# A change to a kernel

A Trainium2 kernel in raw Bass for eight cores. Each change is traced through the code before it is run; then its result is given, and at the end why.

## The inputs

From the reference program:

~~~python
kernel_name = 'mk_seq_preln_d1_jaxref_2048_bbcdf7'
def setup_inputs(seed: int = 0):
    np.random.seed(seed)
    _w = jnp.asarray
    def _L0_attn_setup():
        import jax, jax.numpy as jnp
        import numpy as np
        N_HEAD = 16
        N_KV_HEAD = 4
        HEAD_DIM = 128
        N_EMBD = 2048
        ROPE_BASE = 100000.0
        EPS = 1e-06
        MASK_VAL = -10000.0
        def _rope_tables(t, dtype):
            half = HEAD_DIM // 2
            inv_freq = 1.0 / ROPE_BASE ** (jnp.arange(half, dtype=jnp.float32) / half)
            freqs = jnp.arange(t, dtype=jnp.float32)[:, None] * inv_freq[None, :]
            return (jnp.cos(freqs).astype(dtype), jnp.sin(freqs).astype(dtype))
        def _apply_rope(x, cos, sin):
            x1, x2 = jnp.split(x, 2, axis=-1)
            c = cos[None, :, None, :]
            s = sin[None, :, None, :]
            return jnp.concatenate([x1 * c + x2 * s, -x1 * s + x2 * c], axis=-1)
        def _rms_norm(x):
            return x * jax.lax.rsqrt(jnp.mean(jnp.square(x), axis=-1, keepdims=True) + EPS)
        key = jax.random.key(seed)
        ks = jax.random.split(key, 5)
        b, t = (2, 2048)
        std = 0.02
        return {'x': jax.random.normal(ks[0], (b, t, N_EMBD), dtype=jnp.float32), 'wq': jax.random.normal(ks[1], (N_EMBD, N_HEAD * HEAD_DIM), dtype=jnp.float32) * std, 'wk': jax.random.normal(ks[2], (N_EMBD, N_KV_HEAD * HEAD_DIM), dtype=jnp.float32) * std, 'wv': jax.random.normal(ks[3], (N_EMBD, N_KV_HEAD * HEAD_DIM), dtype=jnp.float32) * std, 'wo': jax.random.normal(ks[4], (N_EMBD, N_EMBD), dtype=jnp.float32) * std}
    _L0_attn_in = _L0_attn_setup()
    def _L0_ffn_setup():
        import jax, jax.numpy as jnp
        import numpy as np
        DIM_IN = 2048
        DIM_HIDDEN = 8192
        key = jax.random.key(seed)
        k_x, k_g, k_u, k_d = jax.random.split(key, 4)
        s_in = 1.0 / np.sqrt(DIM_IN)
        s_hid = 1.0 / np.sqrt(DIM_HIDDEN)
        x = jax.random.normal(k_x, (4, 2048, DIM_IN), dtype=jnp.float32)
        w_gate = jax.random.uniform(k_g, (DIM_HIDDEN, DIM_IN), jnp.float32, -s_in, s_in)
        w_up = jax.random.uniform(k_u, (DIM_HIDDEN, DIM_IN), jnp.float32, -s_in, s_in)
        w_down = jax.random.uniform(k_d, (DIM_IN, DIM_HIDDEN), jnp.float32, -s_hid, s_hid)
        return {'x': x, 'w_gate': w_gate, 'w_up': w_up, 'w_down': w_down}
    _L0_ffn_in = _L0_ffn_setup()
    _d = {
        "L0_attn_x": _L0_attn_in["x"],
        "L0_attn_wq": _L0_attn_in["wq"],
        "L0_attn_wk": _L0_attn_in["wk"],
        "L0_attn_wv": _L0_attn_in["wv"],
        "L0_attn_wo": _L0_attn_in["wo"],
        "L0_ffn_w_gate": _L0_ffn_in["w_gate"],
        "L0_ffn_w_up": _L0_ffn_in["w_up"],
        "L0_ffn_w_down": _L0_ffn_in["w_down"],
    }
    _x0 = _d["L0_attn_x"]
    _d["L0_attn_x"] = jax.random.normal(jax.random.fold_in(jax.random.key(seed), 1), (4, 4096, 2048), dtype=_x0.dtype)
    del _x0
    return _d
~~~

## The kernel

This version passes the check below. Parts that the changes do not touch are left out, as marked.

~~~python
import numpy as np
import ml_dtypes
from contextlib import ExitStack
from collections import namedtuple
import concourse.bass as bass
import concourse.mybir as mybir
from concourse.bass_utils import run_bass_kernel_spmd
F32 = mybir.dt.float32
BF16 = mybir.dt.bfloat16
AF = mybir.ActivationFunctionType
ALU = mybir.AluOpType
BF = ml_dtypes.bfloat16
EPS_LN = 1e-5
EPS_RMS = 1e-6
ROPE_BASE = 100000.0
SCALE = float(np.float32(1.0) / np.sqrt(np.float32(128.0)))
B, T, D, NH, NKV, DH = 4, 4096, 2048, 16, 4, 8192
NS = 4
DK = D // 128
HC = DH // 128
NCORE = 2 * B
RING = 6
LEAD = 3
NPROB = 6
# ... lines 25 to 36 left out
def host_inputs(x, wq, wk, wv, wo, wg, wu, wd):
# ... lines 38 to 54 left out
        "eps": np.tile(np.array([[EPS_LN, EPS_RMS, 1.0] + [0.0] * 5], np.float32), (128, 1)),
# ... lines 56 to 62 left out
    for c in range(NCORE):
# ... lines 64 to 69 left out
        m["xo"] = np.ascontiguousarray(
            xT[:, own_tokens(ct)].reshape(DK, 128, NS, 512).transpose(2, 0, 1, 3))
        co, si = cosT[:, order], sinT[:, order]
        m["cs"] = np.ascontiguousarray(
# ... lines 74 to 86 stand in the diff
Unit = namedtuple("Unit", "u kind g a half bank prev num piece")
# ... lines 88 to 94 stand in the diff
        self.units = []
        self.pieces = []
# ... lines 97 to 100 left out
        self.k_of_pair = {}
        self.k_of_step = {}
        self.make_units()
# ... lines 104 to 119 stand in the diff
            num[s] += 1
            if piece is not None:
                self.piece_end[piece] = u
            return u
        def piece(name, i):
            self.pieces.append((name, i))
            self.piece_end.append(None)
            return len(self.pieces) - 1
# ... lines 128 to 159 stand in the diff
            self.q_unit[1, h] = unit("Q", 1, h, 0, w)
            self.q_pair[0, h] = self.q_pair[1, h] = pair("Q01", 0, h)
        self.window_end = [len(self.units)]
# ... lines 163 to 168 stand in the diff
            for h in range(NH):
                self.q_unit[j + 1, h] = unit("Q", j + 1, h, 0, piece("q", h))
# ... lines 171 to 206 left out
    def add(self, *it):
        self.items.append(it)
    def push(self, due, key, fn):
        self.pending.append((due, key, fn))
    def flush(self):
        again = True
        while again:
            again = False
            for i, (due, key, fn) in enumerate(self.pending):
                if due <= self.t:
                    del self.pending[i]
                    fn()
                    again = True
                    break
# ... lines 221 to 227 left out
    def dma(self, ready, us):
        self.td = max(self.td, ready) + us
        return self.td + 2.0
    def act(self, ready, us):
        self.ta = max(self.ta, ready) + us
        return self.ta
    def dve(self, ready, us):
        self.tv = max(self.tv, ready) + us
        return self.tv
# ... lines 237 to 239 left out
    def load_piece(self):
        w = self.loaded
        self.loaded += 1
        self.add("LW", w)
        self.pool(0, 1.0)
        self.at_piece[w] = self.dma(self.t, 4.8)
    def load_x(self, g):
        def one(dk):
            def fn():
                self.add("LX", g, dk)
                self.pool(0, 1.0)
                self.at_x[g] = self.dma(self.t, 2.4)
            return fn
        for dk in range(DK):
# ... lines 254 to 256 left out
        self.at_v[g] = self.dma(self.t, 19.0)
# ... lines 258 to 278 left out
    def force_pair(self, p):
        for q in range(self.pairs_done, p + 1):
            self.force(("sq", q))
            self.force(("rs", q))
            self.force(("rm", q))
    def unit_ready(self, u):
        un = self.units[u]
# ... lines 286 to 290 left out
        if un.kind == "X":
            r = max(r, self.at_x.get(un.g, 1e9))
            if any(k[:2] == ("lx", un.g) for _, k, _ in self.pending):
# ... lines 294 to 300 stand in the diff
        if un.kind == "O":
            r = max(r, self.at_y.get(un.g, 1e9))
        return r
    def before_unit(self, u):
        un = self.units[u]
# ... lines 306 to 308 left out
        if un.kind in "KQV":
# ... lines 310 to 317 left out
    def after_unit(self, u):
        un = self.units[u]
        t = self.t
        if un.kind == "X":
            if un.half == 0 and un.a == 0:
# ... lines 323 to 333 stand in the diff
                self.force_pair(p - 2)
            self.add("ROPE", u)
            self.free[u] = self.dve(t, 2.0)
            self.add("ADD", u)
            due = self.pool(self.tv, 1.2)
            if un.num % 2:
# ... lines 340 to 345 stand in the diff
                if un.g == 1:
                    for o in range(NOP):
                        self.add("OLD", o)
# ... lines 349 to 354 stand in the diff
            self.add("OST", u)
            if un.num + NOP < NS * DK:
                self.add("OLD", un.num + NOP)
        while self.loaded < len(self.pieces) and self.piece_end[self.loaded - RING] <= u:
            self.load_piece()
        if un.kind == "Q" and un.a == NH - 1 and un.g in (0, 2, 3):
            self.load_x({0: 2, 2: 3, 3: 4}[un.g])
        if un.kind == "O" and un.a == DK - 1 and un.g < 2:
            self.load_v(un.g + 2)
    def group_stats(self, g):
        t0 = self.ta
        if g == 4:
# ... lines 367 to 370 left out
            def one(dk):
                def fn():
                    self.add("LN", dk)
                    self.dve(0, 2.3)
                    if dk == DK - 1:
                        for i in range(2 * NRAW):
                            self.add("FP", i)
                return fn
# ... lines 379 to 385 stand in the diff
        self.at_r[g] = self.act(self.tv, 2.3)
# ... lines 387 to 396 left out
        for dk in range(DK):
            self.push(t0 + gap * dk, ("cn", g, dk), cn(dk))
    def fill(self, nmm, forced):
        done = 0
        while done < nmm and self.pos < self.limit:
            u = self.pos
            un = self.units[u]
            if self.mm == 0:
                if forced:
                    self.before_unit(u)
                r = self.unit_ready(u)
                if r > self.t:
                    if not forced:
                        return done
                    if r < 1e8:
                        self.t = r
                self.before_unit(u)
            lo = self.mm
            hi = DK if un.kind == "C" else min(DK, lo + min(nmm - done, 8))
            if un.kind == "X" and un.a == 1:
                for i in range(self.xsq, min(DK, hi + 2)):
                    self.add("XSQ", u, i)
                    self.act(0, 0.55)
                    self.xsq = i + 1
            self.add("MM", u, lo, hi)
            self.t += (hi - lo) * (0.03 if un.kind == "C" else MMT)
            done += hi - lo
            self.mm = hi
            if hi == DK:
                self.mm = 0
                self.xsq = 0
                self.pos += 1
                self.after_unit(u)
            self.flush()
        return done
# ... lines 432 to 487 left out
    def run(self):
# ... lines 489 to 492 left out
        self.pos = self.mm = self.xsq = 0
        self.loaded = 0
        self.at_piece, self.at_x, self.at_c, self.at_v, self.at_y, self.at_p = {}, {}, {}, {}, {}, {}
# ... lines 496 to 525 stand in the diff
        n0 = len(self.steps)
        ends = [sum(1 for s in self.steps if s.j <= j) for j in range(NS)]
# ... lines 528 to 551 left out
        for dk in range(DK):
# ... lines 553 to 570 left out
def A(t, off, dims):
    return bass.AP(t, off, [list(d) for d in dims])
class Chain:
    def __init__(self, sem):
        self.sem = sem
        self.n = 0
    def mark(self, instr):
        instr.then_inc(self.sem, 1)
        self.n += 1
def build_program():
    plan = Plan()
    units, steps, pairs, batches = plan.units, plan.steps, plan.pairs, plan.batches
    nc = bass.Bass("TRN2", target_bir_lowering=False)
    dram = {}
    for name, shape, dt in [
        ("xg", [NS, DK, 128, 1024], F32), ("xo", [NS, DK, 128, 512], F32),
        ("wq", [NH, 128, 2048], F32), ("wk", [NKV, 128, 2048], F32),
        ("wv", [128, DK * 512], F32), ("wo", [DK, 128, 2048], F32),
# ... lines 589 to 595 stand in the diff
    scr_o1 = nc.dram_tensor("scr_o1", [NS, DK, 128, 512], F32, kind="Internal").ap()
    scr_xn = nc.dram_tensor("scr_xn", [128, DK, 1024], BF16, kind="Internal").ap()
    es = ExitStack()
    def sem(name):
        return es.enter_context(nc.semaphore(name))
    place = [16512]
    def sb(name, ncol, dt=F32, at=None):
        off = place[0] if at is None else at
        t = nc.alloc_sbuf_tensor_at(name, [128, ncol], dt, offset=off)
        if at is None:
# ... lines 606 to 620 stand in the diff
        gated = sb("gated", HC * 1024, BF16, kv_at)
# ... lines 622 to 625 left out
        xb = sb("xb", DK * 1024, BF16, kv_at + 32768)
        qy_at = place[0]
        qy2 = sb("qy2", 2 * 8192, BF16)
        qy = [qy2[:, 0:8192], qy2[:, 8192:16384]]
        ring = [sb(f"ring{i}", 2048, BF16) for i in range(RING)]
        probs = [sb(f"probs{i}", 1024, BF16) for i in range(NPROB)]
        tail_at = place[0]
        t1 = [sb("t1a", 1024), sb("t1b", 1024)]
        t2 = [sb("t2a", 512), sb("t2b", 512)]
        sq = sb("sq", 2048, BF16)
        rinv = sb("rinv", 1024)
        cc = sb("cc", 1024)
        ss = sb("ss", 1024)
        hi = sb("hi", 512, BF16)
        lo = sb("lo", 512, BF16)
        yc = sb("yc", 512)
# ... lines 642 to 645 left out
        cco, sso = op[2], op[3]
        xgs = [xa, xb, xa, xa, xa]
# ... lines 648 to 663 left out
        ps = es.enter_context(nc.psum_tensor("ps", [128, 4096], F32))
        def bank(i, n=1):
            return ps[:, i * 512:(i + n) * 512]
        psY, psR = 4, 5
        d_con = sem("d_con")
# ... lines 669 to 674 stand in the diff
        d_os = [sem(f"d_os{i}") for i in range(NOP)]
# ... lines 676 to 678 left out
        t_un = sem("t_un")
        t_sc = sem("t_sc")
# ... lines 681 to 683 left out
        t_xc = sem("t_xc")
        a_ex = sem("a_ex")
        a_sq = sem("a_sq")
        a_xs = sem("a_xs")
        a_ri = sem("a_ri")
        a_xe = sem("a_xe")
        a_ce = sem("a_ce")
        a_vv = sem("a_vv")
# ... lines 692 to 699 left out
        v_rp = sem("v_rp")
        v_rm = sem("v_rm")
        v_oa = sem("v_oa")
        v_cn = sem("v_cn")
        v_ln = sem("v_ln")
        v_var = sem("v_var")
# ... lines 706 to 715 stand in the diff
        seen = 0
        for un in units:
# ... lines 718 to 748 left out
        def token_sums(e, q):
            blk2 = [[DK * 1024, 128], [8192, 2], [1024, 2], [1, 512]]
            at = 2 * q * 1024
            e.tensor_tensor(A(xt, 4096 + 2 * q * 512, [[12288, 128], [4096, 2], [512, 2], [1, 512]]),
                            A(xa, at, blk2), A(xa, at + 512, blk2), ALU.add)
            one = [[DK * 1024, 128], [1024, 2], [1, 512]]
            v_chain.mark(e.tensor_tensor(A(xt, 2 * q * 512, [[12288, 128], [512, 2], [1, 512]]),
                                         A(xa, at, one), A(xa, at + 8192 + 512, one), ALU.add))
            e.wait_ge(v_ch, v_chain.n)
            mid = A(xa, at + 512, [[DK * 1024, 128], [7680, 2], [1024, 2], [1, 512]])
            e.tensor_tensor(mid, mid, A(xa, at + 8704, [[DK * 1024, 128], [-8704, 2], [1024, 2], [1, 512]]),
                            ALU.subtract).then_inc(v_xt, 1)
        t_p = sem("t_p")
        def own(t, off, width):
            return A(t, off, [[width, 128], [128, 8], [1, 64]])
# ... lines 764 to 774 stand in the diff
                if un.kind == "K":
# ... lines 776 to 784 left out
            xnum = {u: i for i, u in enumerate(xx_units)}
            for it in plan.items:
                if it[0] == "MM":
                    un, first, end = units[it[1]], it[2], it[3]
                    if first == 0:
                        if un.prev is not None:
                            pv = units[un.prev]
                            e.wait_ge(copied[pv.kind], pv.num + 1)
                        if un.piece is not None:
# ... lines 794 to 804 stand in the diff
                            e.wait_ge(a_st, un.g + 1)
                            for m in range(8):
                                lhsT, rhs = part(un, m)
                                mm = e.matmul(ps[:, un.bank * 512 + m:un.bank * 512 + m + 1], lhsT, rhs,
                                              start=True, stop=True)
# ... lines 810 to 838 stand in the diff
                        b0 = (k % 2) * 1024 + c
                        kh = (st.h // 4) * 1024 + m * 128
                        mm = e.matmul(ps[:, b0:b0 + n], kT[g][:, kh:kh + 128],
                                      qy[st.j % 2][:, st.h * 512 + q0:st.h * 512 + q0 + n],
                                      start=True, stop=True)
# ... lines 844 to 851 stand in the diff
                    for i in range(2):
                        s = (p % 2) * 1024 + i * 512
                        mm = e.matmul(ps[:, (k % 2) * 1024 + i * 512:(k % 2) * 1024 + i * 512 + 512],
                                      ones, sq[:, s:s + 512], start=True, stop=True)
                    mm.then_inc(t_sc, 1)
                elif it[0] == "PV":
# ... lines 858 to 860 left out
                    else:
                        e.wait_ge(a_ex, plan.k_of_step[st.n] + 1)
                    if st.first:
# ... lines 864 to 869 stand in the diff
                        mm = e.matmul(ps[:, psY * 512 + q0:psY * 512 + q0 + n],
# ... lines 871 to 873 left out
                    mm.then_inc(t_pv, 1)
                elif it[0] == "SUM":
# ... lines 876 to 881 stand in the diff
                            lhs, pr[:, c:c + n], start=start, stop=stop)
                    if bt[0].masked:
# ... lines 884 to 889 left out
                        for i, (qd, pr, (_, c, q0, n, _m)) in enumerate(parts):
                            mm = quarter(qd, ones32, pr, c, q0, n,
# ... lines 892 to 905 left out
        def attention_scalar(e):
            ch = a_chain
            e.wait_ge(d_con, 32)
            nxs = 0
            for it in plan.items:
                if it[0] == "EXP":
# ... lines 912 to 915 left out
                    e.activation(probs[st.n % NPROB][:, 0:st.ncol],
                                 ps[:, (k % 2) * 1024:(k % 2) * 1024 + st.ncol],
                                 AF.Exp, scale=SCALE).then_inc(a_ex, 1)
                elif it[0] == "SQ":
                    p = it[1]
                    e.wait_ge(p_ad, 2 * p + 2)
# ... lines 922 to 928 stand in the diff
                    k, p = it[1], it[2]
                    e.wait_ge(t_sc, k + 1)
                    if p:
                        e.wait_ge(v_rm, p)
                    e.activation(rinv[:, :], ps[:, (k % 2) * 1024:(k % 2) * 1024 + 1024], AF.Ln,
                                 bias=eps_rms, scale=1.0 / 128.0).then_inc(a_ex, 1)
                    e.wait_ge(a_ex, k + 1)
                    e.activation(rinv[:, :], rinv[:, :], AF.Exp, scale=-0.5).then_inc(a_ri, 1)
                elif it[0] == "XSQ":
# ... lines 938 to 948 stand in the diff
                            for q in range(4):
                                e.wait_ge(d_x[un.g][q], 64 * x_turn[un.g])
                            e.wait_ge(t_un, xx_units[i - 1] + 1)
                            if all_pairs_before[un.u]:
                                e.wait_ge(t_sc, plan.k_of_pair[all_pairs_before[un.u] - 1] + 1)
                        if dk >= 4:
                            e.wait_ge(t_xc, 15 * i + dk - 3)
                        s = dk % 4
                    off = dk * 1024 + un.half * 512
# ... lines 958 to 972 stand in the diff
                    e.activation(rcol[:, un.g * 8:un.g * 8 + 8], bank(un.bank)[:, 0:8],
                                 AF.Copy).then_inc(a_ce, 1)
                elif it[0] == "RST":
# ... lines 976 to 978 left out
                    e.wait_ge(a_sl, ch.n)
                    e.activation(t1[1][:, :], t1[1][:, :], AF.Exp, scale=-0.5).then_inc(a_st, 1)
# ... lines 981 to 997 left out
        def attention_vector(e):
# ... lines 999 to 1001 left out
            for it in plan.items:
# ... lines 1003 to 1030 left out
                elif it[0] == "ROPE":
                    un = units[it[1]]
                    p, half = un.num // 2, un.num % 2
                    ta, tb = t1[p % 2], t2[half]
# ... lines 1035 to 1038 left out
                    elif un.g == 0:
                        c0, s0 = cco[:, :], sso[:, :]
                    else:
# ... lines 1042 to 1047 stand in the diff
                        e.wait_ge(p_ad, un.num - 1)
                    b0 = un.bank * 512
# ... lines 1050 to 1065 left out
                elif it[0] == "RM":
# ... lines 1067 to 1074 left out
                    elif pa.kind == "Q01":
                        e.wait_ge(t_un, plan.group_end["V", 1] + 1)
                        dst = A(qy2, pa.a * 512, [[2 * 8192, 128], [8192, 2], [1, 512]])
                        src = A(t1[pa.p % 2], 0, [[1024, 128], [512, 2], [1, 512]])
                        mul = A(rinv, 0, [[1024, 128], [512, 2], [1, 512]])
                    else:
                        e.wait_ge(t_un, plan.group_end["V", pa.g] + 1)
                        dst = qy[pa.g % 2][:, pa.a * 512:pa.a * 512 + 1024]
                        src, mul = t1[pa.p % 2][:, :], rinv[:, :]
                    tt(dst, src, mul, ALU.mult).then_inc(v_rm, 1)
                elif it[0] == "OADD":
                    un = units[it[1]]
                    i = un.num % NOP
                    e.wait_ge(t_un, un.u + 1)
                    e.wait_ge(d_ol[i], 16 * (un.num // NOP + 1))
# ... lines 1090 to 1099 stand in the diff
                    if g:
                        e.wait_ge(v_rm, all_pairs_before[xx_units[2 * g]])
                    ch.mark(tt(rinv[:, :], t1[0][:, :], t1[0][:, :], ALU.mult))
                    e.wait_ge(v_ch, ch.n)
                    tt(t1[1][:, :], t1[1][:, :], rinv[:, :], ALU.subtract).then_inc(v_var, 1)
                elif it[0] == "TAB":
                    g = it[1]
# ... lines 1107 to 1122 stand in the diff
                        e.wait_ge(a_st, 5)
# ... lines 1124 to 1127 left out
                    e.wait_ge(v_ch, ch.n)
                    tt(x, rinv[:, :], t1[1][:, :], ALU.mult).then_inc(v_ln, 1)
# ... lines 1130 to 1136 left out
        def attention_gpsimd(e):
            for it in plan.items:
                if it[0] == "LX":
# ... lines 1140 to 1142 left out
                    if g == 3 and dk == 0:
                        e.wait_ge(t_un, plan.q_unit[2, NH - 1] + 1)
                    if g == 4:
                        if dk == 0:
                            e.wait_ge(t_un, plan.q_unit[3, NH - 1] + 1)
                            for i in range(NOP):
                                e.wait_ge(d_os[i], 16 * (2 * DK // NOP))
                        src = A(scr_o1.tensor, dk * 128 * 512,
                                [[512, 128], [DK * 128 * 512, 2], [1, 512]])
# ... lines 1152 to 1159 stand in the diff
                    if w >= RING:
                        e.wait_ge(t_un, plan.piece_end[w - RING] + 1)
                    src = dram["wk"] if name == "k" else dram["wq"] if name == "q" else dram["wo"]
                    e.dma_start(out=ring[w % RING][:, :], in_=src[i, :, :]).then_inc(d_w[w % RING], 16)
                elif it[0] == "LV":
                    g = it[1]
                    if g:
                        e.wait_ge(t_un, plan.group_end["O", g - 2] + 1)
# ... lines 1168 to 1181 left out
        def attention_sync(e):
            e.dma_start(out=cb[:, :], in_=dram["cb"][:, :]).then_inc(d_con, 16)
            e.dma_start(out=eps[:, :], in_=dram["eps"][:, :]).then_inc(d_con, 16)
            for it in plan.items:
                if it[0] == "CS":
                    g = it[1]
# ... lines 1188 to 1193 stand in the diff
                    o = it[1]
                    i = o % NOP
                    if o < NOP:
                        e.wait_ge(v_rp, plan.rope_before[2])
                    else:
                        e.wait_ge(d_os[i], 16 * (o // NOP))
                    e.dma_start(out=op[i][:, :], in_=dram["xo"][o // DK, o % DK, :, :]).then_inc(d_ol[i], 16)
# ... lines 1201 to 1603 left out
~~~

## The check

Each version is built for the chip and then run in the instruction-level simulator with its race detector on. The run must end, and the outputs must be finite and agree with the reference within bounds. A version can fail by a data race, a semaphore race, a deadlock, NaN or inf, wrong values, a read of memory that it has not written, or a refusal by the build. The simulator fills memory that was never written with NaN and refuses most reads of bytes that still belong to an earlier tile. The race detector takes semaphore waits and drains, with what follows from them, as order. Queue order serves between TensorE's matmuls and transposes, except in the row-tile case below; on another engine it does not order a compute instruction's write after an earlier compute instruction's read, whatever the distance. It also counts as data races, when nothing orders them, two engines on one PSUM bank and 32-partition quadrant, reads included; two matmuls from different row tiles of one tiling mode into one bank and quadrant; and two Pool instructions in which different Q7 cores both read or both write the same 16 partitions, the cores being counted from each operand's start partition. A wait on an engine's compute instruction covers its earlier compute instructions. Most reads of SBUF or PSUM bytes last written under another tensor's name are refused, padding included.

## Change 1, to the kernel above

~~~diff
--- before.py
+++ after.py
@@ -74,13 +74,14 @@
             np.concatenate([co, co], 0).reshape(128, NS, 1024).transpose(1, 0, 2))
         m["sn"] = np.ascontiguousarray(
             np.concatenate([-si, si], 0).reshape(128, NS, 1024).transpose(1, 0, 2))
-        cb = np.zeros((128, 384), BF)
+        cb = np.zeros((128, 512), BF)
         cb[:, 0:128] = 1.0
         cb[0:128:32, 128:256] = 1.0
         p = np.arange(64)[:, None]
         q = np.arange(64)[None, :]
         cb[0:64, 256:320] = (p <= q)
         cb[64:128, 256:320] = (p < q) if ct == 0 else (p <= q)
+        cb[:, 384:512] = 1.0 / D
         m["cb"] = cb
         maps.append(m)
     return maps
@@ -88,7 +89,7 @@
 Step = namedtuple("Step", "n j h hd tiles ncol masked first final batch mnum")
 Pair = namedtuple("Pair", "p kind g a")
 MMT = 0.2157
-COPY_SEM = {"X": "xe", "C": "ce", "K": "rp", "Q": "rp", "V": "vv", "O": "oa"}
+COPY_SEM = {"A": "cw", "X": "xe", "C": "ce", "K": "rp", "Q": "rp", "V": "vv", "O": "oa"}
 class Plan:
     def __init__(self):
         self.items = []
@@ -104,16 +105,20 @@
         self.make_steps()
         self.run()
     def make_units(self):
-        num = {"xe": 0, "ce": 0, "rp": 0, "vv": 0, "oa": 0}
+        num = {"cw": 0, "xe": 0, "ce": 0, "rp": 0, "vv": 0, "oa": 0}
         at_bank = {}
         self.group_end = {}
+        self.turn = 0
         self.q_unit = {}
         self.q_pair = {}
         self.k_pair = {}
+        self.c_unit = {}
+        self.v_unit = {}
         def unit(kind, g, a, half, piece=None, bank=None):
             u = len(self.units)
             if bank is None:
-                bank = 6 + u % 2
+                bank = 6 + self.turn % 2
+                self.turn += 1
             s = COPY_SEM[kind]
             self.units.append(Unit(u, kind, g, a, half, bank, at_bank.get(bank), num[s], piece))
             at_bank[bank] = u
@@ -128,32 +133,49 @@
         def pair(kind, g, a):
             self.pairs.append(Pair(len(self.pairs), kind, g, a))
             return len(self.pairs) - 1
-        def stats(g):
-            for half in range(2):
-                unit("X", g, 0, half)
-                unit("X", g, 1, half)
-            if g < NS:
-                unit("C", g, 0, 0)
+        def stats(g, banks=(None,) * 4):
+            for i in range(4):
+                unit("X", g, i % 2, i // 2, None, banks[i])
+        def column(g, bank=None):
+            self.c_unit[g] = unit("C", g, 0, 0, None, bank)
+        def key(g, h, pc, banks=(None, None)):
+            unit("K", g, h, 0, pc, banks[0])
+            unit("K", g, h, 1, pc, banks[1])
+            self.k_pair[g] = pair("K", g, h)
         def keys(g, pcs):
             for h in range(NKV):
-                unit("K", g, h, 0, pcs[h])
-                unit("K", g, h, 1, pcs[h])
-                self.k_pair[g] = pair("K", g, h)
+                key(g, h, pcs[h])
+        def value(g, m, bank=None):
+            self.group_end["V", g] = self.v_unit[g, m] = unit("V", g, m, 0, None, bank)
         def values(g):
             for m in range(8):
-                self.group_end["V", g] = unit("V", g, m, 0)
+                value(g, m)
         def wo(j, lo=0, hi=DK):
             for dt in range(lo, hi):
                 self.group_end["O", j] = unit("O", j, dt, 0, piece("o", dt))
-        for i, b in enumerate((6, 7, 0, 1)):
-            unit("X", 0, i % 2, i // 2, None, b)
-        unit("C", 0, 0, 0)
         kp = [piece("k", h) for h in range(NKV)]
-        keys(0, kp)
-        values(0)
-        stats(1)
-        keys(1, kp)
-        values(1)
+        self.a_unit = [unit("A", 0, 0, 0, kp[0], 4), unit("A", 0, 1, 0, kp[1], 2)]
+        stats(0, (6, 7, 0, 1))
+        key(0, 0, kp[0], (4, 5))
+        key(0, 1, kp[1], (2, 3))
+        self.a_unit += [unit("A", 0, 2, 0, kp[2], 6), unit("A", 0, 3, 0, kp[3], 7)]
+        column(0, 0)
+        key(0, 2, kp[2], (6, 7))
+        self.a_unit.append(unit("A", 0, 4, 0, None, 1))
+        for m in range(4):
+            value(0, m, 4 + m % 2)
+        key(0, 3, kp[3], (6, 7))
+        for m in range(4, 8):
+            value(0, m, 4 + m % 2)
+        stats(1, (6, 7, 4, 5))
+        key(1, 0, kp[0], (6, 7))
+        column(1, 4)
+        key(1, 1, kp[1], (5, 4))
+        key(1, 2, kp[2], (6, 7))
+        key(1, 3, kp[3], (5, 4))
+        for m in range(8):
+            value(1, m, (6, 7, 5, 4)[m % 4])
+        self.last_in = dict(at_bank)
         for h in range(NH):
             w = piece("q", h)
             self.q_unit[0, h] = unit("Q", 0, h, 0, w)
@@ -163,6 +185,7 @@
         for j in (1, 2):
             wo(j - 1, 0, STAT_AT)
             stats(j + 1)
+            column(j + 1)
             wo(j - 1, STAT_AT, DK)
             keys(j + 1, [piece("k", h) for h in range(NKV)])
             values(j + 1)
@@ -294,7 +317,7 @@
                 r = 1e9
         if un.kind == "C":
             r = max(r, self.at_r.get(un.g, 1e9))
-        if un.kind in "KQV":
+        if un.kind in "KQV" and (un.g > 1 or un.kind == "Q"):
             r = max(r, self.at_c.get(un.g, 1e9))
         if un.kind == "V":
             r = max(r, self.at_v.get(un.g, 1e9))
@@ -323,11 +346,22 @@
                 self.force_pair(self.pairs_seen - 1)
             self.add("XE", u)
             self.free[u] = self.act(t, 0.7)
-            if un.a == 1 and un.half == 1:
+            if un.a == 1 and un.half == 1 and un.g > 1:
                 self.group_stats(un.g)
         elif un.kind == "C":
             self.add("CE", u)
             self.free[u] = self.act(t, 0.3)
+        elif un.kind == "A":
+            if un.a < NKV:
+                self.add("CW", u)
+                self.free[u] = self.dve(t, 2.3)
+            else:
+                self.add("AE", u)
+                self.free[u] = self.act(t, 0.7)
+                self.at_v[0] = self.at_v[1] = t + 3.0
+                for q in range(4):
+                    self.add("CV", q)
+                    self.dve(self.free[u], 2.3)
         elif un.kind in "KQ":
             p = un.num // 2
             if un.num % 2 == 0 and p >= 2:
@@ -340,6 +374,8 @@
                 self.pairs_seen = p + 1
                 self.pair_chain(p, due)
             if un.kind == "K" and un.g == 0 and un.a == NKV - 1 and un.half == 1:
+                self.add("TQ")
+                self.dve(0, 1.4)
                 self.add("CS", 1)
             if un.kind == "Q" and un.a == NH - 1 and un.g in (1, 2):
                 self.add("CS", un.g + 1)
@@ -349,6 +385,9 @@
         elif un.kind == "V":
             self.add("VEV", u)
             self.free[u] = self.act(t, 0.7)
+            if un.g < 2:
+                self.add("CN", un.g, un.a)
+                self.at_c[un.g] = self.dve(t, 1.2)
         elif un.kind == "O":
             self.add("OADD", u)
             self.free[u] = self.dve(t, 0.8)
@@ -379,7 +418,7 @@
             for dk in range(DK):
                 self.push(tr + 4.0 * dk, ("ln", dk), one(dk))
             return
-        gap = 1.1 if g < 2 else 2.0
+        gap = 2.0
         self.add("VAR", g)
         self.dve(t0, 2.3)
         self.add("RST", g)
@@ -496,30 +535,84 @@
         self.at_r = {}
         self.free = {}
         self.pairs_done = self.pairs_seen = 0
-        self.add("CS", 0)
+        def one(u):
+            self.add("MM", u, 0, DK)
+            self.t = max(self.t, self.at_piece.get(self.units[u].piece, 0.0)) + 1.0
+        def group(us, k, dk, us_first):
+            for u in us:
+                self.add("MM", u, dk, dk + 1)
+            for u in us_first:
+                self.add("MM", u, dk, dk + 1)
+            self.t = max(self.t, k) + MMT * (len(us) + len(us_first))
+        for _ in range(2):
+            self.load_piece()
+        at = []
         for dk in range(DK):
             self.add("LX", 0, dk)
-            self.at_x[0] = self.dma(0, 2.4)
-        for _ in range(4):
+            at.append(self.dma(0, 1.75))
+        self.add("CS", 0)
+        for _ in range(2):
             self.load_piece()
         self.load_v(0)
-        self.at_v[1] = self.at_v[0]
+        self.at_v = {}
+        at_v = self.td + 2.0
         for dk in range(DK):
             self.add("LX", 1, dk)
-            self.at_x[1] = self.dma(0, 2.4)
+            self.at_x[1] = self.dma(0, 1.75)
         for _ in range(2):
             self.load_piece()
+        for u in self.a_unit[:2]:
+            one(u)
+            self.after_unit(u)
+        x0 = self.a_unit[1] + 1
         for dk in range(DK):
-            self.add("XSQ", 1, dk)
-            self.add("XSQ", 3, dk)
-            for u in range(4):
-                self.add("MM", u, dk, dk + 1)
-        self.t = self.at_x[0] + 1.0
-        self.pos = 4
-        for u in range(4):
+            self.add("XSQ", x0 + 1, dk)
+            self.add("XSQ", x0 + 3, dk)
+            group(range(x0, x0 + 4), at[dk], dk, range(x0 + 4, x0 + 8))
+        self.ta = max(self.ta, self.t)
+        for u in range(x0, x0 + 4):
             self.after_unit(u)
-        self.pos = 4
+        self.add("VAR", 0)
+        self.dve(self.ta, 2.3)
+        self.add("RST", 0)
+        self.act(self.tv, 2.3)
+        for u in self.a_unit[2:4]:
+            one(u)
+            self.after_unit(u)
+        self.add("TAB", 0)
+        self.dve(self.ta, 2.6)
+        self.add("MM", self.c_unit[0], 0, DK)
+        self.after_unit(self.c_unit[0])
+        for u in range(x0 + 4, x0 + 8):
+            self.after_unit(u)
         self.limit = self.window_end[0]
+        self.pos = self.c_unit[0] + 1
+        while self.pos < self.a_unit[4]:
+            self.fill(8, True)
+        self.add("MM", self.a_unit[4], 0, DK)
+        self.t = max(self.t, at_v) + DK * MMT
+        self.after_unit(self.a_unit[4])
+        self.pos = self.a_unit[4] + 1
+        x1 = self.v_unit[0, 7] + 1
+        while self.pos < x1:
+            self.fill(8, True)
+        self.force_pair(self.pairs_seen - 1)
+        for dk in range(DK):
+            self.add("XSQ", x1 + 1, dk)
+            self.add("XSD", dk)
+            group(range(x1, x1 + 4), self.at_x[1], dk, ())
+            self.flush()
+        self.ta = max(self.ta, self.t)
+        self.tv = max(self.tv, self.t)
+        for u in range(x1, x1 + 4):
+            self.after_unit(u)
+        self.add("VAR", 1)
+        self.dve(self.ta, 2.3)
+        self.add("RST", 1)
+        self.at_r[1] = self.act(self.tv, 2.3)
+        self.add("TAB", 1)
+        self.dve(self.at_r[1], 2.6)
+        self.pos = x1 + 4
         while self.pos <= self.q_unit[1, LEAD]:
             self.fill(8, True)
         window = -1
@@ -589,7 +682,7 @@
         ("wg", [HC, 128, 2048], F32), ("wu", [HC, 128, 2048], F32),
         ("wd", [DK * 4, 128, 2048], F32),
         ("cs", [NS, 128, 1024], F32), ("sn", [NS, 128, 1024], F32),
-        ("cb", [128, 384], BF16), ("eps", [128, 8], F32),
+        ("cb", [128, 512], BF16), ("eps", [128, 8], F32),
     ]:
         dram[name] = nc.dram_tensor(name, shape, dt, kind="ExternalInput").ap()
     out = nc.dram_tensor("outT", [2, DK, 128, 1024], F32, kind="ExternalOutput").ap()
@@ -606,15 +699,16 @@
             place[0] += ncol * (4 if dt == F32 else 2)
         return t
     with es:
-        cb = sb("cb_s", 384, BF16)
+        cb = sb("cb_s", 512, BF16)
         eps = sb("eps_s", 8)
         rcol = sb("rcol", 32)
-        place[0] = 16512 + 1024
+        place[0] = 16512 + 1280
         ones = cb[:, 0:128]
         selm = cb[:, 128:256]
         mask = cb[:, 256:320]
         zero32 = cb[:, 320:352]
         ones32 = cb[:, 0:32]
+        avg = cb[:, 384:512]
         eps_ln, eps_rms = eps[:, 0:1], eps[:, 1:2]
         xa = sb("xa", DK * 1024, BF16)
         kv_at = place[0]
@@ -669,6 +763,12 @@
         d_w = [sem(f"d_w{i}") for i in range(RING)]
         d_xa = [sem(f"d_xa{i}") for i in range(4)]
         d_xb = [sem(f"d_xb{i}") for i in range(4)]
+        d_x0 = [sem(f"d_x0{i}") for i in range(DK)]
+        v_cw = sem("v_cw")
+        v_cv = sem("v_cv")
+        a_av = sem("a_av")
+        v_xs = sem("v_xs")
+        v_tq = sem("v_tq")
         d_cs = sem("d_cs")
         d_v = sem("d_v")
         d_ol = [sem(f"d_ol{i}") for i in range(NOP)]
@@ -706,10 +806,12 @@
         v_tb = sem("v_tb")
         v_ch = sem("v_ch")
         p_ad = sem("p_ad")
-        copied = {"X": a_xe, "C": a_ce, "K": v_rp, "Q": v_rp, "V": a_vv, "O": v_oa}
+        copied = {"A": v_cw, "X": a_xe, "C": a_ce, "K": v_rp, "Q": v_rp, "V": a_vv, "O": v_oa}
         a_chain, v_chain = Chain(a_sl), Chain(v_ch)
         k_pair, q_pair = plan.k_pair, plan.q_pair
-        x_turn = {0: 1, 1: 1, 2: 2, 3: 3, 4: 4}
+        def centred(g):
+            return 8 * (g + 1) if g < 2 else 16 + DK * (g - 1)
+        x_turn = {1: 1, 2: 1, 3: 2, 4: 3}
         d_x = [d_xa, d_xb, d_xa, d_xa, d_xa]
         xx_units = [un.u for un in units if un.kind == "X" and un.a == 1]
         all_pairs_before = {}
@@ -764,11 +866,15 @@
         def attention_tensor(e):
             def part(un, dk):
                 x = xgs[un.g] if un.kind in "XKQV" else None
+                if un.kind == "A":
+                    if un.a < NKV:
+                        return avg, ring[un.piece % RING][:, dk * 128:dk * 128 + 128]
+                    return avg, qy[1][:, dk * 512:dk * 512 + 512]
                 wt = None if un.piece is None else ring[un.piece % RING]
                 if un.kind == "X":
                     if un.a == 0:
                         return ones, x[:, dk * 1024 + un.half * 512:dk * 1024 + un.half * 512 + 512]
-                    s = dk % 4 if un.g else 2 * (dk % 2) + un.half
+                    s = dk % 4 if un.g > 1 else 2 * (dk % 2) + un.half
                     return ones, sq[:, s * 512:s * 512 + 512]
                 if un.kind == "C":
                     return t1[1][0:1, dk * 128:dk * 128 + 128], eps[0:1, 2:3]
@@ -794,11 +900,15 @@
                             e.wait_ge(d_w[un.piece % RING], 16 * (un.piece // RING + 1))
                         if un.u == 0:
                             e.wait_ge(d_con, 32)
+                        if un.kind == "A" and un.a == NKV:
+                            e.wait_ge(d_v, 16)
+                        if un.kind == "K" and un.g < 2:
+                            e.wait_ge(v_cw, un.a + 1)
                         if un.kind == "X" and un.g:
                             for i in range(4):
                                 e.wait_ge(d_x[un.g][i], 64 * x_turn[un.g])
-                        if un.kind in "KQV" and un.g > 0:
-                            e.wait_ge(v_cn, DK * (un.g + 1))
+                        if un.kind == "Q" or un.kind in "KV" and un.g > 1:
+                            e.wait_ge(v_cn, centred(un.g))
                         if un.kind == "V":
                             e.wait_ge(d_v, 16 * max(1, un.g))
                         if un.kind == "C":
@@ -810,29 +920,33 @@
                             mm.then_inc(t_un, 1)
                             continue
                     for dk in range(first, end):
-                        if un.kind == "X" and un.g == 0 and dk % 4 == 0 and un.a == 0:
-                            e.wait_ge(d_x[0][dk // 4], 64)
+                        if un.kind == "X" and un.g == 0 and un.a == 0:
+                            e.wait_ge(d_x0[dk], 16)
                         if un.kind == "X" and un.a == 1:
                             if un.g == 0:
                                 e.wait_ge(a_xs, 2 * dk + un.half + 1)
+                            elif un.g == 1 and un.half == 1:
+                                e.wait_ge(v_xs, dk + 1)
+                            elif un.g == 1:
+                                e.wait_ge(a_xs, 2 * DK + dk + 1)
                             else:
-                                e.wait_ge(a_xs, DK * xnum[un.u] + dk + 1)
-                        if un.kind == "K" and un.g == 0 and un.a == 0 and un.half == 0:
-                            e.wait_ge(v_cn, dk + 1)
+                                e.wait_ge(a_xs, DK * (xnum[un.u] - 1) + dk + 1)
+                        if un.kind == "V" and un.g == 0 and un.a == 0 and dk % 4 == 0:
+                            e.wait_ge(v_cv, dk // 4 + 1)
                         if un.kind == "O":
                             e.wait_ge(v_ym, NH * un.g + dk + 1)
                         lhsT, rhs = part(un, dk)
-                        mm = e.matmul(bank(un.bank), lhsT, rhs, start=dk == 0, stop=dk == DK - 1)
+                        dst = bank(un.bank)
+                        if un.kind == "A" and un.a < NKV:
+                            dst = dst[:, 0:128]
+                        mm = e.matmul(dst, lhsT, rhs, start=dk == 0, stop=dk == DK - 1)
                         if dk == DK - 1:
                             mm.then_inc(t_un, 1)
                         elif un.kind == "X" and un.a == 1:
                             mm.then_inc(t_xc, 1)
                 elif it[0] == "S":
                     st, k = steps[it[1]], it[2]
-                    if k < 2:
-                        e.wait_ge(a_xe, 4)
-                    else:
-                        e.wait_ge(a_ex, k - 1)
+                    e.wait_ge(a_ex, k - 1)
                     if st.first:
                         e.wait_ge(v_rm, max(q_pair[st.j, st.h], k_pair[st.j]) + 1)
                     for (g, m), c, q0, n, _ in st.tiles:
@@ -844,8 +958,12 @@
                     mm.then_inc(t_sc, 1)
                 elif it[0] == "RS":
                     k, p = it[1], it[2]
-                    if k < 2:
+                    if k == 0:
                         e.wait_ge(a_xe, 4)
+                        e.wait_ge(a_ce, 1)
+                        e.wait_ge(a_av, 1)
+                    elif k == 1:
+                        e.wait_ge(v_rp, 4)
                     else:
                         e.wait_ge(a_ex, k - 1)
                     e.wait_ge(a_sq, p + 1)
@@ -864,6 +982,9 @@
                         e.wait_ge(a_vv, 8 * (st.j + 1))
                         if st.hd:
                             e.wait_ge(v_yc, st.hd)
+                        else:
+                            last = units[plan.last_in[psY]]
+                            e.wait_ge(copied[last.kind], last.num + 1)
                     pr = probs[st.n % NPROB]
                     nt = len(st.tiles)
                     for i, ((g, m), c, q0, n, _) in enumerate(st.tiles):
@@ -876,6 +997,9 @@
                     bt = [steps[n] for n in batches[it[1]]]
                     if bt[0].first and bt[0].hd:
                         e.wait_ge(a_rl, bt[0].hd)
+                    elif bt[0].first:
+                        last = units[plan.last_in[psR]]
+                        e.wait_ge(copied[last.kind], last.num + 1)
                     def quarter(qd, lhs, pr, c, q0, n, start, stop):
                         return e.matmul(
                             ps[32 * qd:32 * qd + 32, psR * 512 + q0:psR * 512 + q0 + n],
@@ -922,7 +1046,7 @@
                     if p >= 2:
                         e.wait_ge(t_sc, plan.k_of_pair[p - 2] + 1)
                     if nxs:
-                        e.wait_ge(t_un, xx_units[nxs - 1] + 1)
+                        e.wait_ge(t_un, nxs)
                     e.activation(sq[:, (p % 2) * 1024:(p % 2) * 1024 + 1024], t1[p % 2][:, :],
                                  AF.Square).then_inc(a_sq, 1)
                 elif it[0] == "RLN":
@@ -938,11 +1062,19 @@
                     un, dk = units[it[1]], it[2]
                     x = xgs[un.g]
                     if un.g == 0:
-                        if un.half == 0 and dk % 4 == 0:
-                            e.wait_ge(d_x[0][dk // 4], 64)
+                        if un.half == 0:
+                            e.wait_ge(d_x0[dk], 16)
                         if dk >= 2:
                             e.wait_ge(t_xc, 2 * (dk - 2) + un.half + 1)
                         s = 2 * (dk % 2) + un.half
+                    elif un.g == 1:
+                        if dk == 0:
+                            for q in range(4):
+                                e.wait_ge(d_xb[q], 64)
+                            e.wait_ge(t_sc, plan.k_of_pair[all_pairs_before[un.u] - 1] + 1)
+                        if dk >= 2:
+                            e.wait_ge(t_xc, 2 * (DK - 1) + 2 * (dk - 2) + 1)
+                        s = 2 * (dk % 2)
                     else:
                         i = xx_units.index(un.u)
                         if dk == 0:
@@ -958,15 +1090,23 @@
                     e.activation(sq[:, s * 512:s * 512 + 512], x[:, off:off + 512],
                                  AF.Square).then_inc(a_xs, 1)
                     if dk == DK - 1:
-                        nxs += 1
+                        nxs = (xx_units[3] if un.g == 1 else un.u) + 1
                 elif it[0] == "XE":
                     un = units[it[1]]
                     e.wait_ge(t_un, un.u + 1)
                     if un.a == 0 and un.half == 0:
                         if all_pairs_before[un.u]:
                             e.wait_ge(v_rm, all_pairs_before[un.u])
+                    if un.a == 0 and un.g < 2:
+                        e.activation(A(op[un.g], un.half * 256, [[512, 128], [64, 4], [1, 64]]),
+                                     A(ps, un.bank * 512, [[4096, 128], [128, 4], [1, 64]]),
+                                     AF.Copy, scale=1.0 / D)
                     e.activation(t1[un.a][:, un.half * 512:un.half * 512 + 512], bank(un.bank),
                                  AF.Copy, scale=1.0 / D).then_inc(a_xe, 1)
+                elif it[0] == "AE":
+                    un = units[it[1]]
+                    e.wait_ge(t_un, un.u + 1)
+                    e.activation(yc[:, :], bank(un.bank), AF.Copy).then_inc(a_av, 1)
                 elif it[0] == "CE":
                     un = units[it[1]]
                     e.wait_ge(t_un, un.u + 1)
@@ -1042,6 +1182,10 @@
                         c0, s0 = own(cc, 0, 1024), own(ss, 0, 1024)
                     e.wait_ge(t_un, un.u + 1)
                     e.wait_ge(v_tb, un.g + 1)
+                    if un.kind == "Q" and un.g == 0:
+                        e.wait_ge(v_tq, 1)
+                    if un.kind == "K" and un.a == 1 and un.half == 0:
+                        e.wait_ge(t_un, plan.c_unit[un.g] + 1)
                     if half == 0 and p >= 2:
                         e.wait_ge(v_rm, p - 1)
                     if un.num >= 2:
@@ -1090,10 +1234,39 @@
                     tt(op[i][:, :], bank(un.bank), op[i][:, :], ALU.add).then_inc(v_oa, 1)
                 elif it[0] == "CN":
                     g, dk = it[1], it[2]
+                    if g < 2:
+                        e.wait_ge(t_un, plan.v_unit[g, dk] + 1)
+                        x = A(xgs[g], dk * 128, [[DK * 1024, 128], [1024, DK], [1, 64]])
+                        tt(x, x, A(op[g], dk * 64, [[512, 128], [0, DK], [1, 64]]),
+                           ALU.subtract).then_inc(v_cn, 1)
+                    else:
+                        if dk == 0:
+                            e.wait_ge(a_xe, 4 * (g + 1))
+                        x = xgs[g][:, dk * 1024:dk * 1024 + 1024]
+                        tt(x, x, t1[0][:, :], ALU.subtract).then_inc(v_cn, 1)
+                elif it[0] == "CW":
+                    un = units[it[1]]
+                    e.wait_ge(t_un, un.u + 1)
+                    w = ring[un.piece % RING]
+                    cols = A(w, 0, [[2048, 128], [128, DK], [1, 128]])
+                    tt(cols, cols, A(ps, un.bank * 512, [[4096, 128], [0, DK], [1, 128]]),
+                       ALU.subtract).then_inc(v_cw, 1)
+                elif it[0] == "CV":
+                    q = it[1]
+                    e.wait_ge(a_av, 1)
+                    w = A(qy2, 8192 + q * 2048, [[2 * 8192, 128], [512, 4], [1, 512]])
+                    tt(w, w, A(yc, 0, [[512, 128], [0, 4], [1, 512]]), ALU.subtract).then_inc(v_cv, 1)
+                elif it[0] == "XSD":
+                    dk = it[1]
                     if dk == 0:
-                        e.wait_ge(a_xe, 4 * (g + 1))
-                    x = xgs[g][:, dk * 1024:dk * 1024 + 1024]
-                    tt(x, x, t1[0][:, :], ALU.subtract).then_inc(v_cn, 1)
+                        for q in range(4):
+                            e.wait_ge(d_xb[q], 64)
+                        e.wait_ge(t_sc, plan.k_of_pair[all_pairs_before[xx_units[3]] - 1] + 1)
+                    if dk >= 2:
+                        e.wait_ge(t_xc, 2 * (DK - 1) + 2 * (dk - 2) + 2)
+                    x = xb[:, dk * 1024 + 512:dk * 1024 + 1024]
+                    q = 2 * (dk % 2) + 1
+                    tt(sq[:, q * 512:q * 512 + 512], x, x, ALU.mult).then_inc(v_xs, 1)
                 elif it[0] == "VAR":
                     g = it[1]
                     e.wait_ge(a_xe, 4 * (g + 1))
@@ -1107,16 +1280,13 @@
                     e.wait_ge(a_st, g + 1)
                     e.wait_ge(d_cs, 32 * (g + 1))
                     r = t1[1][:, :]
-                    if g == 0:
-                        ch.mark(tt(cc[:, :], cc[:, :], r, ALU.mult))
-                        ch.mark(tt(ss[:, :], ss[:, :], r, ALU.mult))
-                        e.wait_ge(v_ch, ch.n)
-                        d8 = [[512, 128], [64, 8], [1, 64]]
-                        e.tensor_copy(A(cco, 0, d8), own(cc, 0, 1024))
-                        e.tensor_copy(A(sso, 0, d8), own(ss, 0, 1024)).then_inc(v_tb, 1)
-                    else:
-                        tt(cc[:, :], cc[:, :], r, ALU.mult)
-                        tt(ss[:, :], ss[:, :], r, ALU.mult).then_inc(v_tb, 1)
+                    tt(cc[:, :], cc[:, :], r, ALU.mult)
+                    tt(ss[:, :], ss[:, :], r, ALU.mult).then_inc(v_tb, 1)
+                elif it[0] == "TQ":
+                    e.wait_ge(v_tb, 1)
+                    d8 = [[512, 128], [64, 8], [1, 64]]
+                    e.tensor_copy(A(cco, 0, d8), own(cc, 0, 1024))
+                    e.tensor_copy(A(sso, 0, d8), own(ss, 0, 1024)).then_inc(v_tq, 1)
                 elif it[0] == "LN":
                     dk = it[1]
                     if dk == 0:
@@ -1152,8 +1322,9 @@
                         dst = A(xa, dk * 1024, [[DK * 1024, 128], [512, 2], [1, 512]])
                         e.dma_start(out=dst, in_=src).then_inc(d_x[g][dk // 4], 16)
                     else:
+                        done = d_x[g][dk // 4] if g else d_x0[dk]
                         e.dma_start(out=xgs[g][:, dk * 1024:dk * 1024 + 1024],
-                                    in_=dram["xg"][g, dk, :, :]).then_inc(d_x[g][dk // 4], 16)
+                                    in_=dram["xg"][g, dk, :, :]).then_inc(done, 16)
                 elif it[0] == "LW":
                     w = it[1]
                     name, i = plan.pieces[w]
@@ -1188,6 +1359,9 @@
                     if g:
                         e.wait_ge(v_rp, plan.rope_before[g])
                         e.wait_ge(v_tb, g)
+                        e.wait_ge(v_tq, 1)
+                    else:
+                        e.wait_ge(d_x0[7], 16)
                     e.dma_start(out=cc[:, :], in_=dram["cs"][g, :, :]).then_inc(d_cs, 16)
                     e.dma_start(out=ss[:, :], in_=dram["sn"][g, :, :]).then_inc(d_cs, 16)
                 elif it[0] == "OLD":
~~~

### Trace

1. Hunks in order.
   - `cb` goes 384→512 columns; columns 384:512 hold 1/D.
   - `COPY_SEM` gains kind "A" (`cw`); `make_units` gets explicit banks and the order A, X, K, V for groups 0 and 1.
   - `unit_ready` and `after_unit` gain "A" (`CW`, `AE`, `CV`), `TQ`, and `CN` after each early V.
   - `run` gets a new prologue.
   - SBUF: `place[0]` is now 16512+1280. New semaphores are `d_x0`, `v_cw`, `v_cv`, `a_av`, `v_xs`, `v_tq`.
   - TensorE: new waits for A, K, X, V and Q; the `S` wait for k<2 is dropped; `RS` gets separate waits for k=0 and k=1; the first PV and SUM wait on `last_in`.
   - ScalarE: `XSQ`, `SQ`, `XE` (own means into `op[g]`) and `AE` into `yc`.
   - VectorE: `ROPE` waits, `CN`, `CW`, `CV`, `XSD`, `TAB`, `TQ`.
   - DMA: `LX` of group 0 posts `d_x0[dk]`; `CS` waits.

2. Constants. `cb_s` takes 1024 bytes, `eps_s` 32 and `rcol` 128, which is 1184 and fits in 1280. 1/2048 is exact in bf16. `cb` is written by the same full-tile DMA, and unit 0 waits `d_con` 32. This closes.

3. Unit numbers for group 0.
   - u0 A0 in bank 4, u1 A1 in bank 2.
   - u2..u5 X in banks 6, 7, 0, 1.
   - u6, u7 K(0,0) in 4, 5; u8, u9 K(0,1) in 2, 3.
   - u10 A2 in 6, u11 A3 in 7, u12 C in 0.
   - u13, u14 K(0,2) in 6, 7.
   - u15 A4 in bank 1.
   - V0..V3 are u16..u19; u20, u21 are K(0,3); V4..V7 follow.
   K numbers under `rp` are 0..3 for u6..u9, 4 for u13 and 5 for u14.

4. Do A0 and A1 block the interleaved start? A0 waits `d_w` and `d_con`; `CW` waits `t_un` 1 and 2. u6 waits `v_cw` 1 for bank 4 and for its weights, u8 waits `v_cw` 2. Both `CW` items precede anything on VectorE that depends on X. `CW` reads one PSUM input and writes bf16 SBUF in place, which is legal. No cycle here.

5. X, group 0. At dk=0 TensorE waits `d_x0[0]` 16; at dk=15, `d_x0[15]` 16. The a=1 units wait `a_xs` 2·dk+half+1, that is 1 and 2 first and 31 and 32 last. `XSQ` at dk=2 waits `t_xc` 1 and 2, posted by the dk=0 matmuls. Slots 2·(dk%2)+half alternate correctly, so this ring advances.

6. Do VectorE items precede their consumers after X? The list gives `XE`×4, `VAR`, `RST`, A2, A3 with `CW`, `TAB`, C with `CE`, then `ROPE` of u6..u9. `ROPE` waits `v_tb` 1 from the earlier `TAB`. The K a=1 `ROPE` waits `t_un` 13, that is C, which reads `t1[1]` and is already in the list. `TAB` waits `d_cs` 32, whose load waits only `d_x0[7]`. All of these progress.

7. Now `RS`. For k=0 the new lines are `e.wait_ge(a_xe, 4)`, `e.wait_ge(a_ce, 1)` and `e.wait_ge(a_av, 1)`. `a_av` is incremented only by `AE`, which waits `t_un >= 16` (`un.u + 1`, u=15). So RS k=0 can start only after A4 has finished on TensorE. Where does RS k=0 stand relative to A4 in the item list?

8. `run` does `while self.pos < self.a_unit[4]: self.fill(8, True)` with pos starting at u13. Two fills of 8 finish u13, and `fill` calls `after_unit(13)`. There `un.kind in "KQ"`, `p = 4 // 2 = 2`, `un.num % 2 == 0 and p >= 2`, hence `self.force_pair(0)`. This runs `force(("sq", 0))`, `force(("rs", 0))`, `force(("rm", 0))`. Only then comes `self.add("ROPE", 13)`. `MM` of A4 is added later, after the loop has also finished u14.

9. Could the RS of pair 0 come after A4 instead? The bodies of `force` and `pair_chain` are left out. The printed need settles the placement of RM: `ROPE` of u13 has `if half == 0 and p >= 2: e.wait_ge(v_rm, p - 1)`, so `v_rm` must reach 1, and VectorE needs RM of pair 0 ahead of that `ROPE`. The force calls name "rs" before "rm" and run before `ROPE`. A natural flush earlier than the force would place RS still earlier. Either way RS precedes `MM` of u15.

10. Is this RS the one with k=0? No S item can exist before Q pairs, and pair 0 is the first RS. RLN of pair 0 reads `ps[:, (k % 2) * 1024 ...]`, banks 0 and 1, which fits the author's choice of waits for banks 0 (C) and 1 (A4). So k=0.

11. The cycle:
   - TensorE executes the items in list order and stops at RS k=0 on `a_av >= 1`.
   - ScalarE's `AE` needs `t_un >= 16`.
   - `t_un` 16 is posted by u15, which is queued behind RS on TensorE.
   The Trainium skill's TensorE page lets only weight loads move ahead; matmuls keep program order, so A4 cannot pass. No other instruction increments `a_av`. TensorE holds for ever with `t_un` at 14.

12. Other places, briefly.
   - `CN` of group 0 waits only `t_un` of its V, yet u20, K(0,3) half 0, follows V0..V3 and has no `v_cn` wait. `CN` 0..3 writes the own 64 tokens of blocks 0..3 in `xa`, where K, by its half and 512 width, presumably reads tokens 0..511 (the K line of `part` is left out). Its `v_rp` wait for bank 6 covers only `ROPE` of u13, before those `CN`s. That is a likely VectorE–TensorE data race.
   - Group 1 has all K before V, so its `CN` is behind K on `t_un`.
   - `op[1]` is reloaded by `OLD` only after `v_rp` of group 1's ropes, which follow `CN` on VectorE.

13. Ranking. The unordered `CN` against K(0,3) sits at u20, after the stop at RS near u14, so it is not reached. The RS cycle holds on every schedule, as it is made of fixed queue order and the waits on `a_av` and `t_un`. The remaining doubt is that `force` is unseen. The forecast is a hang: RS of pair 0 and A4 wait on each other.

Verdict before the run: it deadlocks (chance of passing: 4 in 100).

### Result

The version deadlocked.

~~~text
DeadlockException: Deadlock detected!
simulate(): machine quiescent with 5 timeline(s) still parked — deadlock:
  Core 0: ACT waits for PE, PE waits for ACT.
  Core 0: ACT is stuck at I-23471 (EventSemaphore, just before kernel.py:1057): t_sc (Sem152) is 0 and must be >= 1. PE I-416 (Matmult, kernel.py:972) would add 1, but comes 3 instructions after I-413, where PE is stuck; 623 more instructions would add to it.
  Core 0: PE is stuck at I-413 (EventSemaphore, just before kernel.py:972): a_av (Sem133) is 0 and must be >= 1. ACT I-23476 (Activation, kernel.py:1109) would add 1, but comes 5 instructions after I-23471, where ACT is stuck.
  Core 0: SP is stuck at I-38039 (EventSemaphore, just before kernel.py:1365): v_rp (Sem172) is 4 and must be >= 8. DVE I-28668 (TensorTensor, kernel.py:1209) would add 1, but comes 9 instructions after I-28659, where DVE is stuck; 91 more instructions would add to it.
  Core 0: DVE is stuck at I-28659 (EventSemaphore, just before kernel.py:1228): a_ri (Sem160) is 0 and must be >= 1. ACT I-23474 (Activation, kernel.py:1060) would add 1, but comes 3 instructions after I-23471, where ACT is stuck; 47 more instructions would add to it.
  Core 0: PL is stuck at I-35742 (EventSemaphore, just before kernel.py:1346): v_rp (Sem172) is 4 and must be >= 5. DVE I-28668 (TensorTensor, kernel.py:1209) would add 1, but comes 9 instructions after I-28659, where DVE is stuck; 91 more instructions would add to it.
~~~

## Trying a fix

Steps 7 to 11 found it: PE I-413 is RS k=0's `a_av` wait, and ACT I-23471 holds `AE` (I-23476). Bank 1 needs RLN k=0 before A4 and `AE` before RS k=2. Step 12's `CN` race likely needs K(0,3) to wait for four `CN` items.

~~~diff
--- before.py
+++ after.py
@@ -903,4 +903,7 @@
                         if un.kind == "A" and un.a == NKV:
                             e.wait_ge(d_v, 16)
+                            e.wait_ge(a_ex, 1)
+                        if un.kind == "K" and un.g == 0 and un.a == NKV - 1 and un.half == 0:
+                            e.wait_ge(v_cn, 4)
                         if un.kind == "K" and un.g < 2:
                             e.wait_ge(v_cw, un.a + 1)
@@ -962,9 +965,10 @@
                         e.wait_ge(a_xe, 4)
                         e.wait_ge(a_ce, 1)
-                        e.wait_ge(a_av, 1)
                     elif k == 1:
                         e.wait_ge(v_rp, 4)
                     else:
                         e.wait_ge(a_ex, k - 1)
+                        if k == 2:
+                            e.wait_ge(a_av, 1)
                     e.wait_ge(a_sq, p + 1)
                     for i in range(2):
~~~

RS k=0 no longer needs A4. RLN k=0 stands before `AE` on ScalarE, so `a_ex` reaches 1 without A4, and RS k=2 should follow A4 because its SQ comes after `AE`. The first four `CN` items precede K(0,3) in the list, so that wait can be met, and the centred weights keep its values right. The unseen `force` body and left-out waits on `v_cn` or `op` remain the risk: a second hidden race is possible. Chance of passing: 66 in 100.

The patched version passed the check.

The pass confirms that RS k=0 does not need A4, and that `AE` precedes RS k=2, which the try could only infer with `pair_chain` unseen. The patch cures the fault; not run on a chip. A4 now waits for RLN of pair 0. The `v_cn` hunk rests on a left-out K line and was not tested alone. `COPY_SEM` still maps A4 to `cw`, though `AE` posts `a_av`; a later unit in bank 1 would need that mended.

## Why change 1 failed

A wait may be met only by work that does not stand behind it in an in-order queue. The Trainium skill's TensorE page keeps matmuls in program order and makes ScalarE's queue strict FIFO. Before the change no A4 lay in bank 1, and `RS` for k < 2 waited, for its banks, only for `a_xe` 4, posted by evacuations already listed. A chip would hang too; not run.

The trace in hindsight. The forecast was right. Steps 7 to 11 decided it. The message adds a tighter arm: ACT stops at `RLN`, before `AE`, so `AE` never gets to test `t_un`.

Step 9 rested on the unseen `force` and `pair_chain`; the result confirms that `RS` and `RLN` come first. Step 11's "`t_un` at 14" stays open: an earlier flush inside u13 would give 13.

Step 1 is false for `unit_ready`, which gains none of the items named there: the diff only narrows its `at_c` test to Q and to groups above 1. Step 7 is false in calling `e.wait_ge(a_xe, 4)` a new line: the earlier kernel has it, and only the `a_ce` and `a_av` waits are new.

Step 12 is false in "`v_rp` of group 1's ropes, which follow `CN`": the K ropes of group 1 precede its `CN`, and only Q ropes follow; `rope_before` is not printed. The other fault that step 12 names, `CN` 0..3 against K(0,3), remains a likely race that no run showed: the first run stopped before it, and the patched version orders K(0,3) behind those `CN` items.

To carry over. When a PSUM bank's reuse wait is tied to a new producer, check in the emitted item order of each in-order engine that the producer's matmuls and its evacuation both come before the waiting item and before whatever waits on that item.
